# A change to a kernel

A Trainium2 kernel in raw Bass. Each change is traced through the code before it is run; then its result is given, and at the end why.

## The inputs

The reference program's inputs, by name, type and shape:

~~~text
x: float32 [2, 256, 256]
ctx_768: float32 [2, 4096, 192]
mask_BxS_bf1: bool [2, 256]
mask_BxS2_bf1: bool [2, 4096]
L0_xattn_Wq: float32 [256, 256]
L0_xattn_bq: float32 [256]
L0_xattn_Wk: float32 [192, 256]
L0_xattn_bk: float32 [256]
L0_xattn_Wv: float32 [192, 256]
L0_xattn_bv: float32 [256]
L0_xattn_Wo: float32 [256, 256]
L0_xattn_bo: float32 [256]
L0_attn_Uq: float32 [8, 32, 32]
L0_attn_Vq: float32 [8, 32, 32]
L0_attn_bq: float32 [8, 32]
L0_attn_Uk: float32 [8, 32, 32]
L0_attn_Vk: float32 [8, 32, 32]
L0_attn_bk: float32 [8, 32]
L0_attn_Uv: float32 [8, 32, 32]
L0_attn_Vv: float32 [8, 32, 32]
L0_attn_bv: float32 [8, 32]
L0_ffn_gate_w: float32 [16, 256]
L0_ffn_w1: float32 [16, 256, 128]
L0_ffn_w3: float32 [16, 256, 128]
L0_ffn_w2: float32 [16, 128, 256]
L1_xattn_Wq: float32 [256, 128]
L1_xattn_Wk: float32 [192, 128]
L1_xattn_Wv: float32 [192, 256]
L1_xattn_W_film_in: float32 [256, 512]
L1_xattn_b_film_in: float32 [512]
L1_xattn_W_film_out: float32 [256, 512]
L1_xattn_b_film_out: float32 [512]
L1_xattn_g_norm_in: float32 [256]
L1_xattn_b_norm_in: float32 [256]
L1_xattn_g_norm_out: float32 [256]
L1_xattn_b_norm_out: float32 [256]
L1_xattn_g_ffn: float32 [256]
L1_xattn_b_ffn: float32 [256]
L1_xattn_W1: float32 [256, 1024]
L1_xattn_b1: float32 [1024]
L1_xattn_W2: float32 [1024, 256]
L1_xattn_b2: float32 [256]
L1_xattn_log_dt: float32 [256]
L1_xattn_A_re: float32 [256, 64]
L1_xattn_A_im: float32 [256, 64]
L1_xattn_C_re: float32 [256, 64]
L1_xattn_C_im: float32 [256, 64]
L1_xattn_D_skip: float32 [256]
L1_xattn_mod_gate: float32 []
L1_attn_W_Q: float32 [8, 256, 32]
L1_attn_W_K: float32 [8, 256, 32]
L1_attn_W_V: float32 [8, 256, 32]
L1_attn_W_G: float32 [256, 256]
L1_attn_W_O: float32 [256, 256]
L1_attn_gn_weight: float32 [256]
L1_attn_gn_bias: float32 [256]
L1_ffn_W: float32 [32, 256, 256]
L1_ffn_b: float32 [32, 256]
L1_ffn_ids: int32 [8]
L1_ffn_weights: float32 [8]
~~~

## The kernel

This version passes the check below. Parts that the changes do not touch are left out, as marked.

~~~python
import math
import numpy as np
import concourse.bass as bass
from concourse import mybir
F32 = mybir.dt.float32
BF16 = mybir.dt.bfloat16
F32R = mybir.dt.float32r
I32 = mybir.dt.int32
U8 = mybir.dt.uint8
BYTES = {F32: 4, F32R: 4, BF16: 2, I32: 4, U8: 1}
ALU = mybir.AluOpType
ACT = mybir.ActivationFunctionType
AX = mybir.AxisListType
P = 128
D = 256
DC = 192
DCM = DC - P
NB = 2
S = 256
T = NB * S
NT = T // P
# ... lines 22 to 32 left out
NROW = NSTK * D0 + 1
EPS = 1e-5
class Flag:
    def __init__(self, sem, base):
        self.sem, self.base, self.n = sem, base, 0
    def up(self, ins, by=1):
        self.n += by
        return ins.then_inc(self.sem, by)
    def at(self, n):
        return self.sem, self.base + n
class Steps:
    def __init__(self, eng, own):
        self.eng, self.own, self.last = eng, own, None
    def do(self, ins, flag=None):
        flag = flag or self.own
        flag.up(ins)
        self.last = flag
    def wait(self):
        if self.last:
            self.eng.wait_ge(*self.last.at(self.last.n))
    def then(self, ins, flag=None):
        self.do(ins, flag)
        self.wait()
def constants():
    w = 2 * np.pi * (np.arange(S)[None, :] + 0.5) * np.arange(S)[:, None] / (2 * S)
    dft = np.stack([np.cos(w), np.sin(w), np.cos(w).T / S, np.sin(w).T / S]).astype(np.float32)
# ... lines 59 to 61 left out
    scale = base ** (pos / base_len)
# ... lines 63 to 65 left out
    tabs = []
# ... lines 67 to 71 left out
def build(nc, ins, out):
    pe, act, dve, pool, sp = nc.tensor, nc.scalar, nc.vector, nc.gpsimd, nc.sync
    END = nc.sbuf_usable_end // 32 * 32
    marks, flags, idle = [], [], []
    spot = [-(-nc.sbuf_base // 32) * 32]
    def sb(name, shape, dt=F32):
        size = -(-math.prod(shape[1:]) * BYTES[dt] // 32) * 32
        spot[0] += size
        assert spot[0] <= END, (name, spot[0] - END)
        return nc.alloc_sbuf_tensor_at(name, shape, dt, offset=spot[0] - size)
    def phase_begins(at=None):
        marks.append(spot[0])
        spot[0] = spot[0] if at is None else at
        flags.append([])
    def phase_ends():
        nc.all_engine_barrier()
        spot[0] = marks.pop()
        idle.extend((f.sem, f.base + f.n) for f in flags.pop())
    def flag(name):
        f = Flag(*idle.pop(0)) if idle else Flag(nc.alloc_semaphore(name), 0)
        flags[-1].append(f)
        return f
    def run(*programs):
        with nc.allow_non_contiguous_dma(reason="short vectors and small transposed weights"):
            for program in programs:
                program()
    def row(name):
        return ins[name].rearrange("(a n) -> a n", a=1)
    def halves(name):
        return ins[name].rearrange("(k p) n -> p k n", p=P)
    phase_begins()
    bank = nc.alloc_psum_tensor("bank", [P, 8, 512], F32)
    ident = sb("ident", [P, P])
    identb = sb("identb", [P, P], BF16)
    ones = sb("ones", [P, 512])
# ... lines 107 to 109 left out
    xT = sb("xT", [P, 2, T])
# ... lines 111 to 115 left out
    ln_var, ln_root, ln_made = flag("ln_var"), flag("ln_root"), flag("ln_made")
    turned, xT_made = flag("turned"), flag("xT_made")
    proj_made, x_added = flag("proj_made"), flag("x_added")
    vec = Steps(dve, flag("vec"))
# ... lines 120 to 129 left out
        ident_made.up(pool.affine_select(out=ident[:, :], in_=ident[:, :], compare_op=ALU.not_equal, fill=1.0,
                                         base=0, pattern=[[-1, P]], channel_multiplier=1))
    run(start_sync, start_pool, start_vector)
    def norm_stats(src):
        for i in range(NT):
            vec.do(dve.bn_stats(stats[:, i, :], src[:, i, :]))
        vec.wait()
        for i in range(NT):
            vec.do(dve.bn_aggr(mv[:, i, :], stats[:, i, :]))
        vec.wait()
# ... lines 140 to 152 left out
    def turn_tensor(src, banks=(0, 1)):
        for kt in range(2):
# ... lines 155 to 157 left out
    def turn_scalar(k, banks=(0, 1)):
        for kt in range(2):
            act.wait_ge(*turned.at(2 * k + kt + 1))
# ... lines 161 to 179 left out
    spot[0] = END - 8 * 32 * (LA + LB) * 4
    Ap = [sb(f"Ap{c}", [P, 4, LA, 32]) for c in "ri"]
    Bp = [sb(f"Bp{c}", [P, 4, LB, 32]) for c in "ri"]
    spot[0] = below
# ... lines 184 to 190 left out
    s4_in, wch_made, s4_turned, s4T_made, rabs_made = (flag(n) for n in (
        "s4_in", "wch_made", "s4_turned", "s4T_made", "rabs_made"))
# ... lines 193 to 214 left out
        for dst, src in zip(wch, (are, aim)):
# ... lines 216 to 226 left out
        for k, src in enumerate(s4_src):
# ... lines 228 to 234 left out
        for k, dst in enumerate(s4_dst):
# ... lines 236 to 283 left out
        for name, at, n in WEIGHTS:
# ... lines 285 to 317 left out
            s4_in.up(act.dma_start(tile[:, :, :], ins["L1_xattn_" + n].rearrange("(t p) n -> p t n", p=P)), 16)
# ... lines 319 to 418 left out
    def keys_tensor():
# ... lines 420 to 428 left out
        def turn_tokens(kt):
            if kt == 0:
                pe.wait_ge(*ln_made.at(4))
# ... lines 432 to 478 left out
    NP_, HALF_P = NH // 2, P // 2
# ... lines 480 to 611 left out
    def heads_tensor():
        def max_step(p, u):
# ... lines 614 to 622 left out
            for a in range(2):
                rows = slice(HALF_P * a, HALF_P * a + NROW)
# ... lines 625 to 643 left out
        def scores(p, j):
            at = UNITS * p + 2 * j
            if j == 0:
                pe.wait_ge(*max_read.at(place[p, "rows"] + 1))
            if at >= 2:
                pe.wait_ge(*p_made.at(at - 1))
            for c in range(2):
                k0 = (2 * j + c) * P
                for a in range(2):
                    rows = slice(HALF_P * a, HALF_P * a + NROW)
# ... lines 654 to 679 left out
        for at in range(place[1, LEAD - 1] + 1):
# ... lines 681 to 771 left out
    HA, DA = 8, 32
# ... lines 773 to 802 left out
    def low_tensor():
# ... lines 804 to 812 left out
        pe.wait_ge(*ln_made.at(4 * 2))
# ... lines 814 to 867 left out
    def low_scalar():
# ... lines 869 to 872 left out
        for k in range(2):
            act.wait_ge(*low_up.at(2 + k + 1))
            if k == 0:
                act.wait_ge(*lowb_in.at(48))
                act.wait_ge(*lowq_scaled.at(1))
                qk_made[1].up(act.activation(qk["q"][:, 1, :], bank[:, 6, :], ACT.Identity, bias=lowb[:, 0, 1:2],
                                          scale=float(DA) ** -0.5))
            else:
                qk_made[1].up(act.activation(qk["k"][:, 1, :], bank[:, 7, :], ACT.Identity, bias=lowb[:, 1, 1:2]))
        for i in range(NT):
            act.wait_ge(*mA_made.at(i + 1))
            for m in range(2):
                if i:
                    act.wait_ge(*sA_turned.at(2 * i + m - 1))
                for h in range(4):
                    sA_made.up(act.activation(sA[:, 4 * m + h, :], bank[:, h, m * S:(m + 1) * S], ACT.Exp,
                                              bias=mA[:, 4 * m + h:4 * m + h + 1]))
    def low_vector():
# ... lines 891 to 895 left out
        vec.wait()
# ... lines 897 to 899 left out
        for k, c in enumerate("qk"):
# ... lines 901 to 924 left out
        def divide(u):
# ... lines 926 to 929 left out
            vec.then(dve.tensor_tensor(oA[:, :, :], o[:, :, 0:DA],
                                       rA[:, :].rearrange("p (h a) -> p h a", a=1).to_broadcast([P, 4, DA]), ALU.mult), oA_read)
# ... lines 932 to 941 left out
    run(low_pool, low_sync, low_vector, low_scalar, low_tensor)
    phase_ends()
    NE, FI, TOP, PAD = 16, 128, 4, 4
    phase_begins()
# ... lines 946 to 955 left out
    gate = [sb(f"gate{j}", [P, T]) for j in range(2)]
    hid = [sb(f"hid{j}", [P, T]) for j in range(2)]
    w_in = [flag(f"w_in{i}") for i in range(4)]
    gate_in, gw_turned, gwT_made, lg_made, nm_made, prob_made, gu_made, gate_done, hid_done, y_made, y_added = (
        flag(n) for n in ("gate_in", "gw_turned", "gwT_made", "lg_made", "nm_made", "prob_made", "gu_made", "gate_done",
                          "hid_done", "y_made", "y_added"))
    def moe_sync():
        gate_in.up(sp.dma_start(gwr[:, :], ins["L0_ffn_gate_w"]), 16)
        for e in range(NE):
            if e >= 4:
                sp.wait_ge(*y_made.at(e - 3))
            for k, w in enumerate((ins["L0_ffn_w1"], ins["L0_ffn_w3"])):
                w_in[e % 4].up(sp.dma_start(w13[e % 4][:, k, :, :], w[e].rearrange("(k p) i -> p k i", p=P)), 16)
            w_in[e % 4].up(sp.dma_start(w2e[e % 4][:, :], ins["L0_ffn_w2"][e]), 16)
    def moe_tensor():
        pe.wait_ge(*ln_made.at(4 * 3))
        turn_tensor(tokens_of(xn))
        pe.wait_ge(*gate_in.at(16))
        for kt in range(2):
            t = pe.transpose(bank[:, 2, kt * NE:(kt + 1) * NE], gwr[:, kt * P:(kt + 1) * P], ident[0:NE, 0:NE])
# ... lines 976 to 978 left out
        for i in range(NT):
            for kt in range(2):
                t = pe.matmul(bank[:, 3, i * NE:(i + 1) * NE], xT[:, kt, i * P:(i + 1) * P], gwT[:, kt, :],
                              start=(kt == 0), stop=(kt == 1))
        lg_made.up(t)
        def up(e):
            j = e % 2
            pe.wait_ge(*w_in[e % 4].at(48 * (e // 4 + 1)))
            if e >= 2:
                pe.wait_ge(*hid_done.at(e - 1))
            for k in range(2):
                for kt in range(2):
                    t = pe.matmul(bank[:, 2 * j + k, :], w13[e % 4][:, k, kt, :], xT[:, kt, :], start=(kt == 0), stop=(kt == 1))
            gu_made.up(t)
# ... lines 993 to 1007 left out
    def moe_scalar():
# ... lines 1009 to 1011 left out
        for i in range(NT):
            prob_made.up(act.activation(prob[:, i, 0:NE], lg[:, i, :], ACT.Exp, bias=nm[:, i:i + 1], accum_out=den[:, i:i + 1]))
# ... lines 1014 to 1018 left out
    def moe_vector():
# ... lines 1020 to 1026 left out
        for k in range(PAD):
            vec.do(dve.memset(prob[:, :, NE + k:NE + k + 1], -1.0 - k))
        vec.then(dve.reciprocal(den[:, :], den[:, :]))
        for i in range(NT):
            vec.do(dve.tensor_scalar(prob[:, i, 0:NE], prob[:, i, 0:NE], den[:, i:i + 1], None, ALU.mult))
        vec.wait()
        for i in range(NT):
            vec.do(dve.max(best[:, i, :], prob[:, i, :]))
        vec.wait()
        for k in range(PAD):
            vec.do(dve.memset(best[:, :, TOP + k:TOP + k + 1], -1.0 - k))
        vec.wait()
        for i in range(NT):
            vec.do(dve.match_replace(rest[:, i, :], best[:, i, :], prob[:, i, :], 0.0))
        vec.then(dve.tensor_reduce(den[:, :], best[:, :, 0:TOP], AX.X, ALU.add))
        vec.do(dve.reciprocal(den[:, :], den[:, :]))
        vec.then(dve.tensor_tensor(weight[:, :, :], prob[:, :, 0:NE], rest[:, :, 0:NE], ALU.subtract))
        for i in range(NT):
            vec.do(dve.tensor_scalar(weight[:, i, :], weight[:, i, :], den[:, i:i + 1], None, ALU.mult))
        vec.wait()
# ... lines 1047 to 1066 left out
    run(moe_sync, moe_vector, moe_scalar, moe_tensor)
    phase_ends()
    H1, D1, KTOP = 4, 32, 32
    phase_begins()
    xt = sb("xt", [P, NT, D])
    xh = sb("xh", [P, NT, D])
    c0T = [sb("c0T1", [P, T]), sb("c0T2", [DCM, T])]
    Kf = sb("Kf", [P, 2, 2, D])
    phase_begins()
    tabs = sb("tabs", [P, 4, 2, S])
    KT = sb("KT", [P, 2, D])
    wq1 = sb("wq1", [P, 2, P])
    m8 = sb("m8", [NB, S2], U8)
# ... lines 1080 to 1085 stand in the diff
    wq1_in, mask_in, tabs_in, q1_made, q1_split, q1_stored, mrow_made = (flag(n) for n in (
        "wq1_in", "mask_in", "tabs_in", "q1_made", "q1_split", "q1_stored", "mrow_made"))
    K_made, kst_act, kst_dve, K_stored, KT_in, Kf_made, Kf_copied = (flag(n) for n in (
        "K_made", "kst_act", "kst_dve", "K_stored", "KT_in", "Kf_made", "Kf_copied"))
# ... lines 1090 to 1095 stand in the diff
        for b in range(NB):
            q1_stored.up(sp.dma_start(q1_parts_d[b * P:(b + 1) * P, :, :], q1p[:, :, b * S:(b + 1) * S]), 16)
        sp.wait_ge(*mrow_made.at(1))
        q1_stored.up(sp.dma_start(mask_d, mrow[:, :]), 16)
        sp.wait_ge(*kst_act.at(4))
        sp.wait_ge(*kst_dve.at(4))
        for q in range(4):
            for t in range(2):
                at = t * P + q * 32
                K_stored.up(sp.dma_start(K_d.rearrange("(a b) d -> b a d", b=LB)[:, :, at:at + 32],
# ... lines 1106 to 1112 stand in the diff
        pe.wait_ge(*wq1_in.at(16))
        pe.wait_ge(*xT_made.at(10))
        for kt in range(2):
            t = pe.matmul(bank[:, 2, :], wq1[:, kt, :], xT[:, kt, :], start=(kt == 0), stop=(kt == 1))
        q1_made.up(t)
        pe.wait_ge(*powers_made.at(1))
        for t_ in range(2):
            hs = slice(t_ * NSTATE, (t_ + 1) * NSTATE)
            for g in range(32):
                at = (t_ * 32 + g) * LA
                for c in range(2):
                    for q in range(4):
# ... lines 1125 to 1130 stand in the diff
        pe.wait_ge(*kst_dve.at(4))
        for c in range(2):
            for ft in range(2):
                for lt in range(2):
                    t = pe.matmul(bank[:, 4 + c, ft * D:(ft + 1) * D], tabs[:, c, lt, ft * P:(ft + 1) * P], KT[:, lt, :],
                                  start=(lt == 0), stop=(lt == 1))
            Kf_made.up(t)
    kp = bank[:, 4:8, :].rearrange("p c n -> p (c n)").rearrange("p (t g a) -> p t g a", t=2, g=32)
    def prep_scalar():
        norm_scalar(3)
        turn_scalar(4)
        norm_scalar(4)
        act.wait_ge(*K_made.at(1))
# ... lines 1144 to 1149 stand in the diff
    def prep_vector():
        norm_vector(xt, x)
        vec.wait()
        norm_vector(xh, xt)
        dve.wait_ge(*q1_made.at(1))
        vec.then(dve.tensor_scalar(q1f[:, :], bank[:, 2, :], 1.0 / math.sqrt(D1), None, ALU.mult))
        split3_vector(lambda k: q1p[:, k, :], q1f[:, :], q1r[:, :], q1_split)
        dve.wait_ge(*mask_in.at(16))
        mrow_made.up(dve.tensor_scalar(mrow[:, :], m8[:, :], 1e18, -1e18, ALU.mult, ALU.add))
        dve.wait_ge(*K_made.at(1))
# ... lines 1160 to 1167 stand in the diff
    NG = S2 // GC
    HALF = S2 // 2
    NQ = 8
# ... lines 1171 to 1180 stand in the diff
    spare = sb("spare", [P, S2])
    below = sb("below", [P, S2], BF16)
    minus = sb("minus", [P, P], BF16)
    cand = sb("cand", [P, NG, 8])
    cleft = sb("cleft", [P, NG * 8])
# ... lines 1186 to 1192 left out
    cn = [sb(f"cn{j}", [P, 4, DC]) for j in range(2)]
    aT = [xT[:, j, :].rearrange("p (c q) -> p c q", c=4) for j in range(2)]
    c0 = xn[:, :, 0:DC]
    tm8 = sb("tm8", [P, NT], U8)
    tmask = sb("tmask", [P, NT])
    ctxn_d = ins["ctx_768"].rearrange("b (c p) d -> b p c d", p=P)
# ... lines 1199 to 1202 left out
    s_made, s_taken, sel, over_made, over_summed, over_in, exact, picked = (flag(n) for n in (
        "s_made", "s_taken", "sel", "over_made", "over_summed", "over_in", "exact", "picked"))
# ... lines 1205 to 1213 left out
    LATE = NTL - 2
    def turns(s):
        return int(2 <= s < NTL + 2), int(s + 1 < NTL)
# ... lines 1217 to 1220 left out
    def nth_cut(t, k):
        return pieces_before(t + 2) + sum(turns(t + 2)) * k
# ... lines 1223 to 1225 left out
    def best_sync():
        def load_keys(b, h):
            if b:
                sp.wait_ge(*s_made.at(nth_cut(H1 + h, 3) + 1))
            kd = k1_parts_d[b * P + h * D1:b * P + (h + 1) * D1, :, :]
            for s, part in enumerate((0, 1, 2, 0)):
# ... lines 1232 to 1234 left out
        mask1_in.up(sp.dma_start(mq[0:2 * NB, :], mask_d.rearrange("b (a n) -> (b a) n", a=2)), 16)
        qd = q1_parts_d.rearrange("(m d) s q -> d m s q", d=D1)
        for s, part in enumerate((0, 0, 0, 2)):
# ... lines 1238 to 1242 left out
        tm_in.up(sp.dma_start(tm8[:, :], ins["mask_BxS_bf1"].rearrange("b (t p) -> p (b t)", p=P)), 16)
        next_keys = {2: 0, 4: 1, 7: 2, 10: 3}
        for at in range(NQ * NGRP):
            if at in next_keys:
                load_keys(1, next_keys[at])
# ... lines 1248 to 1253 stand in the diff
            q = slice(qt * P, (qt + 1) * P)
            b0 = 2 * (nth % 3)
            if nth >= 3:
                pe.wait_ge(*s_taken.at(nth - 2))
            keys = [slice((2 * k + c) * 512, (2 * k + c + 1) * 512) for c in range(2)]
# ... lines 1259 to 1266 left out
            s_made.up(m)
# ... lines 1268 to 1272 left out
        def cut_score(t, k):
            pe.wait_ge(*below_made.at(4 * t + k + 1))
            piece(t, k, nth_cut(t, k), True)
        def sum_over(t):
# ... lines 1277 to 1280 left out
            over_summed.up(pe.matmul(bank[0:1, 6, 0:1], over[:, :], ones[:, 0:1], start=True, stop=True))
        def turn_quad(grp, n):
# ... lines 1283 to 1289 left out
            pe.wait_ge(*over_in.at(min(NTL, 4 * grp + 6 + (n >= 2) + (n >= 5))))
            for c in range(4):
                k0 = (4 * n + c) * P
                m = pe.transpose(bank[:, 6, c * P:(c + 1) * P], total[grp % 3][:, k0:k0 + P], ident[:, :])
            total_turned.up(m)
        def weigh_quad(grp, n):
# ... lines 1296 to 1300 left out
            for c in range(4):
                m = pe.matmul(bank[:, 7, grp % 2 * 256:grp % 2 * 256 + DC], aT[at % 2][:, c, :], cn[at % 2][:, c, :],
                              start=(n == 0 and c == 0), stop=(n == NQ - 1 and c == 3))
            c0_made.up(m)
        pe.wait_ge(*consts_made.at(2 * NB + 1))
# ... lines 1306 to 1309 left out
        for s in range(NTL + 2):
            for k in range(4):
                if s >= 2:
                    cut_score(s - 2, k)
                if s + 1 < NTL:
                    score(s + 1, k)
                if k == 0 and 1 <= s <= NTL:
# ... lines 1317 to 1328 left out
        for k, (lo, n) in enumerate(((0, P), (P, DCM))):
            for i in range(NT):
                if k == 0:
                    pe.wait_ge(*c0_masked.at(i + 1))
                m = pe.transpose(bank[0:n, 4 + k, i * P:(i + 1) * P], c0[:, i, lo:lo + n], ident[:, :])
            c0_turned.up(m)
    def best_scalar():
        def copy_scores(t, k):
            nth = nth_piece(t, k)
            b0 = 2 * (nth % 3)
            act.wait_ge(*s_made.at(nth + 1))
# ... lines 1340 to 1343 left out
            s_taken.up(act.copy(home(t)[:, k * 1024:(k + 1) * 1024], bank[:, b0:b0 + 2, :].rearrange("p c n -> p (c n)")))
        def sum_best(t):
            j = t % 2
            act.wait_ge(*picked.at(t + 1))
            e_summed.up(act.activation(etop[:, :], top[j][:, :], ACT.Exp, bias=ntop[:, j:j + 1], accum_out=ssum[:, j:j + 1]))
        def log_sum(t):
            j = t % 2
            act.wait_ge(*e_summed.at(t + 1))
            lsum_made.up(act.activation(lsum[:, j:j + 1], ssum[:, j:j + 1], ACT.Ln, scale=float(H1)))
        def exp_bias(t):
            j = t % 2
            act.wait_ge(*lsum_made.at(t + 1))
            ebias_made.up(act.activation(ebias[:, j:j + 1], lsum[:, j:j + 1], ACT.Identity, bias=ntop[:, j:j + 1], scale=-1.0))
        def mark_below(t, k):
            if t:
                act.wait_ge(*s_made.at(nth_cut(t - 1, k) + 1))
            part = slice(k * 1024, (k + 1) * 1024)
            below_made.up(act.activation(below[:, part], home(t)[:, part], ACT.Relu, bias=steep_thr[:, t % 2:t % 2 + 1],
                                         scale=-STEEP))
        def exps(t, k):
            nth = nth_cut(t, k)
# ... lines 1365 to 1367 left out
            act.wait_ge(*s_made.at(nth + 1))
            s_taken.up(act.activation(home(t)[:, k * 1024:(k + 1) * 1024], bank[:, b0:b0 + 2, :].rearrange("p c n -> p (c n)"),
                                      ACT.Exp, bias=ebias[:, t % 2:t % 2 + 1]))
        def copy_quad(grp, n):
# ... lines 1372 to 1375 left out
            aT_made.up(act.copy(xT[:, at % 2, :], bank[:, 6, :]))
# ... lines 1377 to 1379 left out
        for s in range(NTL + 2):
            for k in range(4):
                if s >= 2:
                    exps(s - 2, k)
                if s + 1 < NTL:
                    copy_scores(s + 1, k)
                if 1 <= s <= NTL:
# ... lines 1387 to 1397 left out
        for k, n in enumerate((P, DCM)):
            act.wait_ge(*c0_turned.at(k + 1))
            c0T_made.up(act.copy(c0T[k][:, :], bank[0:n, 4 + k, :]))
    def best_vector():
# ... lines 1402 to 1406 left out
        def take8(dst, src, left, done):
            dve.wait_ge(*done.at(done.n))
            done.up(dve.max(dst, src))
            dve.wait_ge(*done.at(done.n))
            done.up(dve.match_replace(left, dst, src, LOW))
# ... lines 1412 to 1445 left out
        def add_late(t, k):
            part = slice(k * 1024, (k + 1) * 1024)
            dve.wait_ge(*s_taken.at(nth_cut(t, k) + 1))
# ... lines 1449 to 1453 left out
        def copy_c0(grp):
# ... lines 1455 to 1457 left out
            c0_copied.up(dve.tensor_copy(c0[:, grp, :], bank[:, 7, grp % 2 * 256:grp % 2 * 256 + DC]))
            dve.wait_ge(*c0_copied.at(grp + 1))
            c0_masked.up(dve.tensor_scalar(c0[:, grp, :], c0[:, grp, :], tmask[:, grp:grp + 1], None, ALU.mult))
        for r in range(2 * NB):
            consts_made.up(dve.tensor_copy(pick[r][:, :], identb[:, r:r + 1].to_broadcast([P, P])))
# ... lines 1463 to 1465 left out
        for s in range(NTL + 2):
            for k in range(4):
                if s < NTL:
                    candidates(s, k)
                if k == 0 and 1 <= s <= NTL:
                    over_to_sbuf(s - 1)
                if k == (s < NTL) and 1 <= s <= NTL:
                    settle(s - 1)
                if s >= NTL:
                    add_late(s - 2, k)
            if s < NTL:
# ... lines 1477 to 1480 left out
    def best_pool():
# ... lines 1482 to 1484 left out
        for t in range(LATE):
# ... lines 1486 to 1488 left out
            for k in range(4):
                part = slice(k * 1024, (k + 1) * 1024)
                pool.wait_ge(*s_taken.at(nth_cut(t, k) + 1))
                if added.n >= 4:
                    pool.wait_ge(*added.at(added.n - 3))
# ... lines 1494 to 1648 stand in the diff
    NQD = 2 * NB
    KA = 8
    phase_begins()
    wr_ = {c: sb(f"wr_{c}", [P, 2, D]) for c in "QKVGO"}
    wsw = {c: sb(f"wsw_{c}", [P, 2, D]) for c in "QK"}
    rtab = sb("rtab", [P, 4, 2, S])
    rmask = sb("rmask", [P, 3, P])
    gnv = sb("gnv", [P, 2, D])
    qkr = {c: sb(f"qkr_{c}", [P, 2, T]) for c in "QK"}
    rtmp = sb("rtmp", [P, T])
# ... lines 1659 to 1681 left out
    def ret_sync():
        for c in "QKV":
            for k in range(2):
                ret_in.up(sp.dma_start(wr_[c][:, k, :].rearrange("p (h e) -> p h e", h=HR),
                                       ins["L1_attn_W_" + c][:, k * P:(k + 1) * P, :].rearrange("h p e -> p h e")), 16)
        for c in "GO":
            ret_in.up(sp.dma_start(wr_[c][:, :, :], halves("L1_attn_W_" + c)), 16)
        for k in range(4):
            ret_in.up(sp.dma_start(rtab[:, k, :, :], ins["rotary"][k].rearrange("(t p) n -> p t n", p=P)), 16)
        for k, n in enumerate(("weight", "bias")):
            ret_in.up(sp.dma_start(gnv[:, k, :], row("L1_attn_gn_" + n).to_broadcast([P, D])), 16)
        ids_in.up(sp.dma_start(ids[:, :], row("L1_ffn_ids")), 16)
        ids_in.up(sp.dma_start(wts[:, :], row("L1_ffn_weights").to_broadcast([P, KA])), 16)
        sp.wait_ge(*ids_in.at(32))
        for k in range(KA):
            a = sp.value_load(ids[0:1, k:k + 1], min_val=0, max_val=31)
            wsel_in.up(sp.dma_start(wsel[:, k, :, :], ins["L1_ffn_W"][bass.ds(a, 1), :, :]
                                    .rearrange("a (t p) d -> p (a t) d", p=P)), 16)
            wsel_in.up(sp.dma_start(bsel[:, k, :], ins["L1_ffn_b"][bass.ds(a, 1), :]), 16)
# ... lines 1701 to 1703 left out
    def ret_pool():
# ... lines 1705 to 1711 left out
        for k, dst in enumerate((gnw, gnb)):
            gn_made.up(pool.tensor_tensor(dst[:, :, :], gr[:, :, :], gnv[:, k:k + 1, :].to_broadcast([P, NT, D]), ALU.mult))
    def ret_tensor():
        pe.wait_ge(*ln_made.at(4 * 8))
# ... lines 1716 to 1719 left out
        for n, c in enumerate("QK"):
            for m in range(2):
                if n:
                    pe.wait_ge(*rot_done.at(m + 1))
                for k, w in enumerate((wr_[c], wsw[c])):
                    for kt in range(2):
                        t = pe.matmul(bank[:, 2 * m + k, :], w[:, kt, m * P:(m + 1) * P], xT[:, kt, :],
                                      start=(kt == 0), stop=(kt == 1))
                rot_made.up(t)
        for i in range(NT):
            for k, c in enumerate("VG"):
                for kt in range(2):
                    t = pe.matmul(bank[:, 4 + i, k * D:(k + 1) * D], xT[:, kt, i * P:(i + 1) * P], wr_[c][:, kt, :],
                                  start=(kt == 0), stop=(kt == 1))
            vg_made.up(t)
        def scores(n):
# ... lines 1736 to 1738 left out
            for lo, w, at in ((0, 2 * P, 0), (P, P, 2 * P)):
                for h in range(4):
                    r = slice(h * DR, (h + 1) * DR)
                    t = pe.matmul(bank[:, h, at:at + w], qkr["K"][r, m, b * S + lo:b * S + lo + P],
                                  qkr["Q"][r, m, b * S + lo:b * S + lo + w], start=True, stop=True)
            r_scored.up(t)
        def weigh(n):
            b, m = n // 2, n % 2
            pe.wait_ge(*r_masked.at(n + 1))
            for h in range(4):
                cols = slice((4 * m + h) * DR, (4 * m + h + 1) * DR)
                s = sR[n % 2]
                vv = [vr[:, b * 2 + kt, cols] for kt in range(2)]
# ... lines 1752 to 1764 left out
        for kt in range(2):
            for ot in range(2):
                t = pe.transpose(bank[:, 2 + kt, ot * P:(ot + 1) * P], wmix[:, ot, kt * P:(kt + 1) * P], ident[:, :])
            mix_turned.up(t)
        pe.wait_ge(*yr_made.at(NB))
        turn_tensor(lambda i, kt: flat(yr, i)[:, kt * P:(kt + 1) * P])
        pe.wait_ge(*xT_made.at(16))
        project_tensor(xT, wr_["O"], None, 4)
        pe.wait_ge(*ln_made.at(4 * 9))
# ... lines 1774 to 1776 left out
        project_tensor(xT, wmT, bmix[0:1, :], 4)
    def ret_scalar():
        norm_scalar(7)
        turn_scalar(6)
        for i in range(NT):
            act.wait_ge(*vg_made.at(i + 1))
            vg_copied.up(act.copy(vr[:, i, :], bank[:, 4 + i, 0:D]))
            vg_copied.up(act.activation(gr[:, i, :], bank[:, 4 + i, D:2 * D], ACT.Silu))
        act.preload_act_table_set("sqrt_and_others")
        for b in range(NB):
            act.wait_ge(*r_weighed.at(2 * (b + 1)))
            yr_copied.up(act.copy(yr[:, 2 * b:2 * b + 2, :, :].rearrange("p t h d -> p t (h d)"), bank[:, 4 + 2 * b:6 + 2 * b, 0:D]))
            act.wait_ge(*gv_made.at(b + 1))
            gv_root.up(act.sqrt(gv[:, 2 * b:2 * b + 2, :], gv[:, 2 * b:2 * b + 2, :]))
        for kt in range(2):
            act.wait_ge(*mix_turned.at(kt + 1))
            wmT_made.up(act.copy(wmT[:, kt, :], bank[:, 2 + kt, 0:D]))
# ... lines 1794 to 1796 left out
    def ret_vector():
# ... lines 1798 to 1816 left out
        for n, c in enumerate("QK"):
            for m in range(2):
                dve.wait_ge(*rot_made.at(2 * n + m + 1))
                ctab, stab = (rtab[:, 2 * n + k, m:m + 1, :].to_broadcast([P, NB, S]) for k in range(2))
                turned_q, raw_c, raw_s, part = (a.rearrange("p (b s) -> p b s", b=NB) for a in (
# ... lines 1822 to 1827 left out
        for n in range(NQD):
# ... lines 1829 to 1831 left out
            r_masked.up(dve.tensor_tensor(sR[n % 2][:, :, :, :].rearrange("p h c q -> p h (c q)"), bank[:, 0:4, 0:3 * P],
                                          rmask[:, :, :].rearrange("p (a c) q -> p a (c q)", a=1).to_broadcast([P, 4, 3 * P]),
# ... lines 1834 to 1856 left out
        vec.wait()
# ... lines 1858 to 1881 left out
~~~

## The check

Each version is built for the chip and then run in the instruction-level simulator with its race detector on. The run must end, and the outputs must be finite and agree with the reference within bounds. A version can fail by a data race, a semaphore race, a deadlock, NaN or inf, wrong values, a read of memory that it has not written, or a refusal by the build. The simulator fills memory that was never written with NaN and refuses most reads of bytes that still belong to an earlier tile.

## Change 1, to the kernel above

~~~diff
--- before.py
+++ after.py
@@ -1080,6 +1080,14 @@
     mrow = sb("mrow", [NB, S2], BF16)
     q1f, q1r, q1p = sb("q1f", [P, T]), sb("q1r", [P, T]), sb("q1p", [P, 3, T], BF16)
     kst = sb("kst", [P, LA, 2, 32])
+    wv1, wv2 = sb("wv1", [P, D]), sb("wv2", [DCM, D])
+    film = sb("film", [P, 2, 2, 2 * D])
+    wvT = sb("wvT", [P, 2, DC])
+    wvf1, wvf2 = sb("wvf1", [P, 2, 2 * D]), sb("wvf2", [DCM, 2, 2 * D])
+    norm_in = sb("norm_in", [P, 2, D])
+    wvf_d = nc.dram_tensor("wvf_d", [DC, 2, 2 * D], F32).ap()
+    film_in, wv_turned, wvT_made, wvf_made, wvf_copied, wvf_stored, norm_in_in = (flag(n) for n in (
+        "film_in", "wv_turned", "wvT_made", "wvf_made", "wvf_copied", "wvf_stored", "norm_in_in"))
     mask_d = nc.dram_tensor("mask_d", [NB, S2], BF16).ap()
     q1_parts_d = nc.dram_tensor("q1_parts_d", [NB * P, 3, S], BF16).ap()
     K_d = nc.dram_tensor("K_d", [S, D], F32).ap()
@@ -1090,6 +1098,12 @@
     def prep_sync():
         wq1_in.up(sp.dma_start(wq1[:, :, :], halves("L1_xattn_Wq")), 16)
         mask_in.up(sp.dma_start(m8[:, :], ins["mask_BxS2_bf1"]), 16)
+        film_in.up(sp.dma_start(wv1[:, :], ins["L1_xattn_Wv"][0:P, :]), 16)
+        film_in.up(sp.dma_start(wv2[:, :], ins["L1_xattn_Wv"][P:DC, :]), 16)
+        for k, n in enumerate(("in", "out")):
+            film_in.up(sp.dma_start(film[:, k, :, :], halves("L1_xattn_W_film_" + n)), 16)
+        for k, n in enumerate(("g_norm_in", "b_norm_in")):
+            norm_in_in.up(sp.dma_start(norm_in[:, k, :], row("L1_xattn_" + n).to_broadcast([P, D])), 16)
         for k in range(2):
             tabs_in.up(sp.dma_start(tabs[:, k, :, :], ins["dft"][k].rearrange("(t p) n -> p t n", p=P)), 16)
         sp.wait_ge(*q1_split.at(1))
@@ -1106,7 +1120,11 @@
                                          kst[32 * q:32 * q + LB, :, t, :]), 16)
         sp.wait_ge(*K_stored.at(16 * 8))
         KT_in.up(sp.dma_start(KT[:, :, :], K_d.rearrange("(t p) d -> p t d", p=P)), 16)
+        sp.wait_ge(*wvf_copied.at(4))
+        wvf_stored.up(sp.dma_start(wvf_d[0:P], wvf1[:, :, :]), 16)
+        wvf_stored.up(sp.dma_start(wvf_d[P:DC], wvf2[:, :, :]), 16)
         sp.wait_ge(*q1_stored.at(48))
+        sp.wait_ge(*wvf_stored.at(32))
     def prep_tensor():
         pe.wait_ge(*ln_made.at(4 * 4))
         turn_tensor(tokens_of(xt))
@@ -1125,6 +1143,20 @@
                         t = pe.matmul(bank[32 * q:32 * q + LB, 4 + at // 512, at % 512:at % 512 + LA],
                                       Bp[c][hs, q, :, g], Ap[c][hs, q, :, g], start=(c == 0), stop=(c == 1))
         K_made.up(t)
+        pe.wait_ge(*film_in.at(64))
+        for kt in range(2):
+            pe.transpose(bank[:, 3, kt * DC:kt * DC + P], wv1[:, kt * P:(kt + 1) * P], ident[:, :])
+            t = pe.transpose(bank[:, 3, kt * DC + P:(kt + 1) * DC], wv2[:, kt * P:(kt + 1) * P], ident[0:DCM, 0:DCM])
+        wv_turned.up(t)
+        pe.wait_ge(*wvT_made.at(1))
+        for rows, at, n in ((slice(0, P), 0, 0), (slice(P, DC), P, 1)):
+            for k in range(2):
+                if n:
+                    pe.wait_ge(*wvf_copied.at(k + 1))
+                for kt in range(2):
+                    t = pe.matmul(bank[0:rows.stop - rows.start, k, :], wvT[:, kt, rows], film[:, k, kt, :],
+                                  start=(kt == 0), stop=(kt == 1))
+                wvf_made.up(t)
         pe.wait_ge(*KT_in.at(16))
         pe.wait_ge(*tabs_in.at(32))
         pe.wait_ge(*kst_act.at(4))
@@ -1144,6 +1176,12 @@
         for q in range(4):
             rows = slice(32 * q, 32 * q + LB)
             kst_act.up(act.copy(kst[rows, :, 0, :].rearrange("p a g -> p g a"), kp[rows, 0, :, :]))
+        act.wait_ge(*wv_turned.at(1))
+        wvT_made.up(act.copy(wvT[:, :, :].rearrange("p k c -> p (k c)"), bank[:, 3, 0:2 * DC]))
+        for n, (dst, rows) in enumerate(((wvf1, P), (wvf2, DCM))):
+            for k in range(2):
+                act.wait_ge(*wvf_made.at(2 * n + k + 1))
+                wvf_copied.up(act.copy(dst[:, k, :], bank[0:rows, k, :]))
         for c in range(2):
             act.wait_ge(*Kf_made.at(c + 1))
             Kf_copied.up(act.copy(Kf[:, c, :, :].rearrange("p f d -> p (f d)"), bank[:, 4 + c, :]))
@@ -1160,8 +1198,13 @@
         for q in range(4):
             rows = slice(32 * q, 32 * q + LB)
             kst_dve.up(dve.tensor_copy(kst[rows, :, 1, :].rearrange("p a g -> p g a"), kp[rows, 1, :, :]))
+        dve.wait_ge(*norm_in_in.at(32))
+        for i in range(NT):
+            vec.then(dve.tensor_tensor(xh[:, i, :], xh[:, i, :], norm_in[:, 0, :], ALU.mult))
+            vec.then(dve.tensor_tensor(xh[:, i, :], xh[:, i, :], norm_in[:, 1, :], ALU.add))
     run(prep_sync, prep_vector, prep_scalar, prep_tensor)
     phase_ends()
+    film_in, tabs_in, vecs_in, ff_in, ff2_in = (flag(n) for n in ("film_in", "tabs_in", "vecs_in", "ff_in", "ff2_in"))
     phase_begins()
     NTL, NGRP = NB * 2 * H1, NB * 2
     GC = 128
@@ -1171,10 +1214,26 @@
     NEX = 10
     LOW = -3e38
     STEEP = 2.0 ** 66
+    HID = 4 * D
+    MT = HID // P
+    NAMES = ("g_norm_out", "b_norm_out", "D_skip", "b2")
+    beneath = spot[0]
+    tabs = sb("film_tabs", [P, 4, 2, S])
+    wvf1, wvf2 = sb("wvf1_", [P, 2, 2 * D]), sb("wvf2_", [DCM, 2, 2 * D])
+    gb = sb("gb", [P, 2, 2 * D])
+    vecs = sb("vecs", [P, len(NAMES), D])
+    mgate = sb("mgate", [P, 1])
+    W1 = sb("W1", [P, 2, HID])
+    W2 = sb("W2", [P, MT, D])
+    b1 = sb("b1", [P, MT])
+    gcol = sb("gcol", [P, 2, 2])
+    ahead_top = spot[0]
+    spot[0] = beneath
     K1s = sb("K1s", [P, H1, S2], BF16)
     qA = sb("qA", [P, NB * H1, S], BF16)
     mq = sb("mq", [P, S2 // 2], BF16)
     qB = sb("qB", [P, NB * H1, S], BF16)
+    assert ahead_top <= spot[0], (ahead_top, spot[0])
     pick = [sb(f"pick{r}", [P, P], BF16) for r in range(2 * NB)]
     total = [sb(f"total{i}", [P, S2]) for i in range(3)]
     work = [sb(f"work{i}", [P, S2]) for i in range(3)]
@@ -1248,6 +1307,21 @@
             if at >= 2:
                 sp.wait_ge(*c0_made.at(at - 1))
             cn_in[at % 2].up(sp.dma_start(cn[at % 2][:, :, :], ctxn_d[at // (2 * NQ)][:, at % NQ * 4:at % NQ * 4 + 4, :]), 16)
+        sp.wait_ge(*s_made.at(nth_cut(NTL - 1, 3) + 1))
+        film_in.up(sp.dma_start(wvf1[:, :, :], wvf_d[0:P]), 16)
+        film_in.up(sp.dma_start(wvf2[:, :, :], wvf_d[P:DC]), 16)
+        film_in.up(sp.dma_start(mgate[:, :], ins["L1_xattn_mod_gate"].rearrange("(a n) -> a n", a=1).to_broadcast([P, 1])), 16)
+        for k, n in enumerate(("in", "out")):
+            film_in.up(sp.dma_start(gb[:, k, :], row("L1_xattn_b_film_" + n).to_broadcast([P, 2 * D])), 16)
+        for k in range(4):
+            tabs_in.up(sp.dma_start(tabs[:, k, :, :], ins["dft"][k].rearrange("(t p) n -> p t n", p=P)), 16)
+        for k, n in enumerate(NAMES):
+            vecs_in.up(sp.dma_start(vecs[:, k, :], row("L1_xattn_" + n).to_broadcast([P, D])), 16)
+        ff_in.up(sp.dma_start(W1[:, :, :], halves("L1_xattn_W1")), 16)
+        for k, n in enumerate(("g_ffn", "b_ffn")):
+            ff_in.up(sp.dma_start(gcol[:, k, :], ins["L1_xattn_" + n].rearrange("(k p) -> p k", p=P)), 16)
+        ff_in.up(sp.dma_start(b1[:, :], ins["L1_xattn_b1"].rearrange("(k p) -> p k", p=P)), 16)
+        ff2_in.up(sp.dma_start(W2[:, :, :], halves("L1_xattn_W2")), 16)
     def best_tensor():
         def piece(t, k, nth, cut):
             b, qt, h = t // 8, t // H1 % 2, t % H1
@@ -1494,155 +1568,140 @@
                 added.up(pool.tensor_tensor(acc[:, part], acc[:, part], home(t)[:, part], ALU.add))
     run(best_sync, best_pool, best_vector, best_scalar, best_tensor)
     phase_ends()
-    HID = 4 * D
-    MT = HID // P
-    NAMES = ("g_norm_in", "b_norm_in", "g_norm_out", "b_norm_out", "g_ffn", "b_ffn", "D_skip")
     phase_begins()
-    tabs = sb("film_tabs", [P, 4, 2, S])
-    wv1, wv2 = sb("wv1", [P, D]), sb("wv2", [DCM, D])
-    film = sb("film", [P, 2, 2, 2 * D])
-    bfilm = sb("bfilm", [1, 2, 2 * D])
-    vecs = sb("vecs", [P, 7, D])
-    mgate = sb("mgate", [P, 1])
-    W1 = sb("W1", [P, 2, HID])
-    W2 = sb("W2", [P, MT, D])
-    b1 = sb("b1", [P, MT])
-    b2 = sb("b2", [1, D])
-    ctT = sb("ctT", [P, 2, T])
     mod = sb("mod", [P, 2, NT, 2 * D])
-    Xf = sb("Xf", [P, 2, 2, NB, D])
     Yf = sb("Yf", [P, 2, 2, NB, D])
-    tmpf = sb("tmpf", [P, NB, D])
+    tmpf = sb("tmpf", [P, 2, NB, D])
+    xd = sb("xd", [P, NT, D])
     xt2 = sb("xt2", [P, NT, D])
     ffh = sb("ffh", [P, MT, T])
+    W1g = sb("W1g", [P, 2, HID])
+    b1g = sb("b1g", [P, MT])
     VEC = {n: vecs[:, k, :] for k, n in enumerate(NAMES)}
-    film_tabs_in = flag("film_tabs_in")
-    film_in, vecs_in, ff_in, ct_made, ctT_made, mod_made, mod_copied, xh_made = (flag(n) for n in (
-        "film_in", "vecs_in", "ff_in", "ct_made", "ctT_made", "mod_made", "mod_copied", "xh_made"))
-    Xf_made, Xf_copied, Yf_made, y_back, hf_made, ff_up, ffh_made, ff_down = (flag(n) for n in (
-        "Xf_made", "Xf_copied", "Yf_made", "y_back", "hf_made", "ff_up", "ffh_made", "ff_down"))
-    def film_sync():
-        film_in.up(sp.dma_start(wv1[:, :], ins["L1_xattn_Wv"][0:P, :]), 16)
-        film_in.up(sp.dma_start(wv2[:, :], ins["L1_xattn_Wv"][P:DC, :]), 16)
-        film_in.up(sp.dma_start(mgate[:, :], ins["L1_xattn_mod_gate"].rearrange("(a n) -> a n", a=1).to_broadcast([P, 1])), 16)
-        for k, n in enumerate(("in", "out")):
-            film_in.up(sp.dma_start(film[:, k, :, :], halves("L1_xattn_W_film_" + n)), 16)
-            film_in.up(sp.dma_start(bfilm[:, k, :], row("L1_xattn_b_film_" + n)), 16)
-        for k in range(4):
-            film_tabs_in.up(sp.dma_start(tabs[:, k, :, :], ins["dft"][k].rearrange("(t p) n -> p t n", p=P)), 16)
-        for k, n in enumerate(NAMES):
-            vecs_in.up(sp.dma_start(vecs[:, k, :], row("L1_xattn_" + n).to_broadcast([P, D])), 16)
-        ff_in.up(sp.dma_start(W1[:, :, :], halves("L1_xattn_W1")), 16)
-        ff_in.up(sp.dma_start(W2[:, :, :], halves("L1_xattn_W2")), 16)
-        ff_in.up(sp.dma_start(b2[:, :], row("L1_xattn_b2")), 16)
-        ff_in.up(sp.dma_start(b1[:, :], ins["L1_xattn_b1"].rearrange("(k p) -> p k", p=P)), 16)
+    gb_made, mod_made, mod_taken, xh_made, b1_made, b1_done, W1g_made = (flag(n) for n in (
+        "gb_made", "mod_made", "mod_taken", "xh_made", "b1_made", "b1_done", "W1g_made"))
+    Xf_made, Xf_read, Yf_made, y_back, ff_up, ffh_made, ff_down = (flag(n) for n in (
+        "Xf_made", "Xf_read", "Yf_made", "y_back", "ff_up", "ffh_made", "ff_down"))
     def film_tensor():
-        pe.wait_ge(*film_in.at(16 * 7))
-        for m in range(2):
-            pe.matmul(bank[:, m, :], wv1[:, m * P:(m + 1) * P], c0T[0][:, :], start=True, stop=False)
-            ct_made.up(pe.matmul(bank[:, m, :], wv2[:, m * P:(m + 1) * P], c0T[1][:, :], start=False, stop=True))
-        pe.wait_ge(*ctT_made.at(2))
-        for k in range(2):
-            if k:
-                pe.wait_ge(*mod_copied.at(NT))
+        def modulations(k):
             for i in range(NT):
-                for kt in range(2):
-                    pe.matmul(bank[:, 4 + i, :], ctT[:, kt, i * P:(i + 1) * P], film[:, k, kt, :], start=(kt == 0), stop=False)
-                mod_made.up(pe.matmul(bank[:, 4 + i, :], ones[0:1, 0:P], bfilm[0:1, k, :], start=False, stop=True))
+                if k:
+                    pe.wait_ge(*mod_taken.at(i + 1))
+                pe.matmul(bank[:, 4 + i, :], c0T[0][:, i * P:(i + 1) * P], wvf1[:, k, :], start=True, stop=False)
+                mod_made.up(pe.matmul(bank[:, 4 + i, :], c0T[1][:, i * P:(i + 1) * P], wvf2[:, k, :], start=False, stop=True))
+        pe.wait_ge(*film_in.at(16 * 5))
+        modulations(0)
+        pe.wait_ge(*ff_in.at(16 * 4))
+        for m in range(MT):
+            for kt in range(2):
+                t = pe.matmul(bank[:, 3, m:m + 1], W1[:, kt, m * P:(m + 1) * P], gcol[:, 1, kt:kt + 1], start=(kt == 0), stop=(kt == 1))
+        b1_made.up(t)
         xhv = xh[:, :, :].rearrange("p (b t) d -> p t b d", b=NB)
-        pe.wait_ge(*xh_made.at(1))
-        pe.wait_ge(*film_tabs_in.at(64))
-        for c in range(2):
-            for ft in range(2):
+        pe.wait_ge(*tabs_in.at(64))
+        pe.wait_ge(*b1_done.at(1))
+        pe.wait_ge(*xh_made.at(NT))
+        for ft in range(2):
+            for c in range(2):
                 for lt in range(2):
-                    t = pe.matmul(bank[:, c * 2 + ft, :], tabs[:, c, lt, ft * P:(ft + 1) * P], xhv[:, lt, :, :],
+                    t = pe.matmul(bank[:, 2 * ft + c, :], tabs[:, c, lt, ft * P:(ft + 1) * P], xhv[:, lt, :, :],
                                   start=(lt == 0), stop=(lt == 1))
-                Xf_made.up(t)
-        pe.wait_ge(*Yf_made.at(4))
-        for nt in range(2):
-            for k, (c, ft) in enumerate(((0, 0), (0, 1), (1, 0), (1, 1))):
-                t = pe.matmul(bank[:, nt, :], tabs[:, 2 + c, ft, nt * P:(nt + 1) * P],
-                              Yf[:, c, ft, :, :].rearrange("p b d -> p (b d)"), start=(k == 0), stop=(k == 3))
+            Xf_made.up(t)
+        modulations(1)
+        for ft in range(2):
+            pe.wait_ge(*Yf_made.at(2 * (ft + 1)))
+            for nt in range(2):
+                for c in range(2):
+                    t = pe.matmul(bank[:, nt, :], tabs[:, 2 + c, ft, nt * P:(nt + 1) * P],
+                                  Yf[:, c, ft, :, :].rearrange("p b d -> p (b d)"), start=(ft == 0 and c == 0), stop=(ft == 1 and c == 1))
         y_back.up(t)
-        pe.wait_ge(*hf_made.at(NT))
+        pe.wait_ge(*ln_made.at(4 * 7))
         turn_tensor(tokens_of(xh), banks=(2, 3))
-        pe.wait_ge(*ff_in.at(64))
+        pe.wait_ge(*W1g_made.at(2))
+        pe.wait_ge(*ff2_in.at(16))
         pe.wait_ge(*xT_made.at(12))
-        for m in range(MT):
+        def up(m):
             if m >= 2:
                 pe.wait_ge(*ffh_made.at(m - 1))
             for kt in range(2):
-                t = pe.matmul(bank[:, 2 + m % 2, :], W1[:, kt, m * P:(m + 1) * P], xT[:, kt, :], start=(kt == 0), stop=(kt == 1))
+                t = pe.matmul(bank[:, 2 + m % 2, :], W1g[:, kt, m * P:(m + 1) * P], xT[:, kt, :], start=(kt == 0), stop=(kt == 1))
             ff_up.up(t)
-        pe.wait_ge(*ffh_made.at(MT))
-        pe.wait_ge(*mod_copied.at(2 * NT))
-        for i in range(NT):
-            for m in range(MT):
-                pe.matmul(bank[:, 4 + i, 0:D], ffh[:, m, i * P:(i + 1) * P], W2[:, m, :], start=(m == 0), stop=False)
-            ff_down.up(pe.matmul(bank[:, 4 + i, 0:D], ones[0:1, 0:P], b2[0:1, :], start=False, stop=True))
+        up(0)
+        for m in range(MT):
+            if m + 1 < MT:
+                up(m + 1)
+            pe.wait_ge(*ffh_made.at(m + 1))
+            for i in range(NT):
+                t = pe.matmul(bank[:, 4 + i, 0:D], ffh[:, m, i * P:(i + 1) * P], W2[:, m, :], start=(m == 0), stop=(m == MT - 1))
+                if m == MT - 1:
+                    ff_down.up(t)
     def film_scalar():
-        for m in range(2):
-            act.wait_ge(*ct_made.at(m + 1))
-            ctT_made.up(act.copy(ctT[:, m, :], bank[:, m, :]))
-        act.wait_ge(*film_in.at(16 * 7))
-        for k in range(2):
-            for i in range(NT):
-                act.wait_ge(*mod_made.at(NT * k + i + 1))
-                mod_copied.up(act.activation(mod[:, k, i, :], bank[:, 4 + i, :], ACT.Copy, scale=mgate[:, 0:1]))
-        for c in range(2):
-            for ft in range(2):
-                act.wait_ge(*Xf_made.at(2 * c + ft + 1))
-                Xf_copied.up(act.copy(Xf[:, c, ft, :, :].rearrange("p b d -> p (b d)"), bank[:, c * 2 + ft, :]))
         norm_scalar(5)
         turn_scalar(5, banks=(2, 3))
-        act.wait_ge(*ff_in.at(64))
+        act.wait_ge(*b1_done.at(1))
         for m in range(MT):
             act.wait_ge(*ff_up.at(m + 1))
-            ffh_made.up(act.activation(ffh[:, m, :], bank[:, 2 + m % 2, :], ACT.Gelu, bias=b1[:, m:m + 1]))
+            ffh_made.up(act.activation(ffh[:, m, :], bank[:, 2 + m % 2, :], ACT.Gelu, bias=b1g[:, m:m + 1]))
         norm_scalar(6)
     def film_vector():
-        def affine(dst, src, g, b, i):
-            vec.then(dve.tensor_tensor(dst[:, i, :], src[:, i, :], VEC[g], ALU.mult))
-            vec.then(dve.tensor_tensor(dst[:, i, :], dst[:, i, :], VEC[b], ALU.add))
-        def modulate(dst, k, i):
-            vec.then(dve.scalar_tensor_tensor(dst[:, i, :], mod[:, k, i, 0:D], 1.0, dst[:, i, :], ALU.add, ALU.mult))
-            vec.then(dve.tensor_tensor(dst[:, i, :], dst[:, i, :], mod[:, k, i, D:2 * D], ALU.add))
-        dve.wait_ge(*vecs_in.at(16 * 7))
-        dve.wait_ge(*mod_copied.at(2 * NT))
-        for i in range(NT):
-            affine(xh, xh, "g_norm_in", "b_norm_in", i)
-            modulate(xh, 0, i)
-        xh_made.up(dve.tensor_copy(tmpf[:, 0, 0:1], xh[:, 0, 0:1]))
-        dve.wait_ge(*Xf_copied.at(4))
+        def take(k, i):
+            dve.wait_ge(*mod_made.at(NT * k + i + 1))
+            vec.then(dve.scalar_tensor_tensor(mod[:, k, i, :], bank[:, 4 + i, :], mgate[:, 0:1], gb[:, k, :], ALU.mult, ALU.add),
+                     mod_taken)
+        dve.wait_ge(*film_in.at(16 * 5))
+        for k in range(2):
+            vec.do(dve.tensor_scalar(gb[:, k, :], gb[:, k, :], mgate[:, 0:1], None, ALU.mult))
+        vec.wait()
+        vec.then(dve.tensor_scalar(gb[:, :, 0:D], gb[:, :, 0:D], 1.0, None, ALU.add))
+        for i in range(NT):
+            take(0, i)
+            vec.then(dve.tensor_tensor(xh[:, i, :], mod[:, 0, i, 0:D], xh[:, i, :], ALU.mult))
+            vec.then(dve.tensor_tensor(xh[:, i, :], xh[:, i, :], mod[:, 0, i, D:2 * D], ALU.add), xh_made)
+        dve.wait_ge(*b1_made.at(1))
+        b1_done.up(dve.tensor_tensor(b1g[:, :], bank[:, 3, 0:MT], b1[:, :], ALU.add))
+        for kt in range(2):
+            W1g_made.up(dve.tensor_scalar(W1g[:, kt, :], W1[:, kt, :], gcol[:, 0, kt:kt + 1], None, ALU.mult))
+        dve.wait_ge(*vecs_in.at(16 * len(NAMES)))
         for ft in range(2):
             kb = [Kf[:, c, ft:ft + 1, :].to_broadcast([P, NB, D]) for c in range(2)]
-            Xc, Xs = (Xf[:, c, ft, :, :] for c in range(2))
-            for c, (a0, a1, op) in enumerate(((kb[0], kb[1], ALU.subtract), (kb[1], kb[0], ALU.add))):
-                vec.then(dve.tensor_tensor(Yf[:, c, ft, :, :], Xc, a0, ALU.mult))
-                vec.then(dve.tensor_tensor(tmpf[:, :, :], Xs, a1, ALU.mult))
-                vec.then(dve.tensor_tensor(Yf[:, c, ft, :, :], Yf[:, c, ft, :, :], tmpf[:, :, :], op), Yf_made)
+            Xc, Xs = (bank[:, 2 * ft + c, :].rearrange("p (b d) -> p b d", b=NB) for c in range(2))
+            dve.wait_ge(*Xf_made.at(ft + 1))
+            if ft:
+                vec.wait()
+            vec.do(dve.tensor_tensor(Yf[:, 0, ft, :, :], Xc, kb[0], ALU.mult))
+            vec.do(dve.tensor_tensor(tmpf[:, 0, :, :], Xs, kb[1], ALU.mult))
+            vec.do(dve.tensor_tensor(Yf[:, 1, ft, :, :], Xc, kb[1], ALU.mult))
+            Xf_read.up(dve.tensor_tensor(tmpf[:, 1, :, :], Xs, kb[0], ALU.mult))
+            vec.wait()
+            dve.wait_ge(*Xf_read.at(ft + 1))
+            vec.do(dve.tensor_tensor(Yf[:, 0, ft, :, :], Yf[:, 0, ft, :, :], tmpf[:, 0, :, :], ALU.subtract), Yf_made)
+            vec.do(dve.tensor_tensor(Yf[:, 1, ft, :, :], Yf[:, 1, ft, :, :], tmpf[:, 1, :, :], ALU.add), Yf_made)
+        for i in range(NT):
+            take(1, i)
+            vec.do(dve.tensor_tensor(xd[:, i, :], xh[:, i, :], VEC["D_skip"], ALU.mult))
+            vec.do(dve.tensor_tensor(xt[:, i, :], xt[:, i, :], mod[:, 1, i, D:2 * D], ALU.add))
+        vec.wait()
         dve.wait_ge(*y_back.at(1))
         for i in range(NT):
             b, nt = i // 2, i % 2
-            vec.then(dve.tensor_tensor(xh[:, i, :], xh[:, i, :], VEC["D_skip"], ALU.mult))
-            vec.then(dve.tensor_tensor(xh[:, i, :], bank[:, nt, b * D:(b + 1) * D], xh[:, i, :], ALU.add))
-            modulate(xh, 1, i)
-            vec.then(dve.tensor_tensor(xt2[:, i, :], xh[:, i, :], xt[:, i, :], ALU.add))
+            vec.then(dve.tensor_tensor(xd[:, i, :], bank[:, nt, b * D:(b + 1) * D], xd[:, i, :], ALU.add))
+            vec.then(dve.tensor_tensor(xd[:, i, :], xd[:, i, :], mod[:, 1, i, 0:D], ALU.mult))
+            vec.then(dve.tensor_tensor(xt2[:, i, :], xd[:, i, :], xt[:, i, :], ALU.add))
         norm_vector(xh, xt2)
+        for i in range(NT):
+            vec.do(dve.tensor_tensor(xt2[:, i, :], xt2[:, i, :], VEC["b2"], ALU.add))
+            vec.do(dve.tensor_tensor(x[:, i, :], x[:, i, :], VEC["b_norm_out"], ALU.add))
         vec.wait()
         for i in range(NT):
-            vec.then(dve.tensor_tensor(xh[:, i, :], xh[:, i, :], VEC["g_ffn"], ALU.mult))
-            vec.then(dve.tensor_tensor(xh[:, i, :], xh[:, i, :], VEC["b_ffn"], ALU.add), hf_made)
-        for i in range(NT):
             dve.wait_ge(*ff_down.at(i + 1))
-            vec.then(dve.tensor_tensor(xt2[:, i, :], bank[:, 4 + i, 0:D], xt2[:, i, :], ALU.add))
+            vec.do(dve.tensor_tensor(xt2[:, i, :], bank[:, 4 + i, 0:D], xt2[:, i, :], ALU.add))
+        vec.wait()
         dve.wait_ge(*xT_made.at(12))
         norm_vector(xh, xt2)
         vec.wait()
         for i in range(NT):
-            affine(xh, xh, "g_norm_out", "b_norm_out", i)
+            vec.then(dve.tensor_tensor(xh[:, i, :], xh[:, i, :], VEC["g_norm_out"], ALU.mult))
             vec.then(dve.tensor_tensor(x[:, i, :], x[:, i, :], xh[:, i, :], ALU.add))
-    run(film_sync, film_vector, film_scalar, film_tensor)
+    run(film_vector, film_scalar, film_tensor)
     phase_ends()
     phase_ends()
     HR, DR = 8, 32
~~~

### Trace

1. The hunks in order.
- Prep allocations: `wv1`, `wv2`, `film`, `wvT`, `wvf1`, `wvf2`, `norm_in`, DRAM `wvf_d`, and seven flags.
- `prep_sync`: four loads on `film_in`, two on `norm_in_in`, two stores of `wvf`, and a final wait on `wvf_stored`.
- `prep_tensor`: transposes into bank 3, then matmuls into banks 0 and 1.
- `prep_scalar`: the copies out of those banks. `prep_vector`: the affine on `xh`.
- Five flags made between phases. In the best phase, the film inputs are laid at `beneath`, under `K1s`/`qA`/`mq`/`qB`, with an assert on `ahead_top`.
- `best_sync`: the film loads at its tail.
- Film phase: buffers `mod`, `Yf`, `tmpf`, `xd`, `xt2`, `ffh`, `W1g`, `b1g`; all its programs are rewritten and `film_sync` is dropped.

2. Prep PSUM. Bank 3 receives columns 0..383 (`2 * DC`), below 512. `wv2` is [64, 256] and its identity is `ident[0:DCM, 0:DCM]`, which fits. Banks 0 and 1 were last used by `turn_tensor(tokens_of(xt))`; `pe.wait_ge(*xT_made.at(10))` precedes the new matmuls, so the ScalarE copies are done. The second row group waits `wvf_copied.at(k + 1)`: bank 0 after copy 1, bank 1 after copy 2. Closed.

3. Prep counts. `film_in` receives 2 + 2 loads = 64, and PE waits 64. `norm_in_in` receives 32, and DVE waits 32. `wvf_made` reaches 4, and ScalarE waits 1..4. `sp.wait_ge(*wvf_copied.at(4))` stands after the `KT_in` issue, so K stores do not wait for the new matmuls. ScalarE reaches `wv_turned` after its `kst` copies, and PE reaches the transposes after `K_made`. No cycle arises. `wvf_stored.at(32)` before the barrier covers the DRAM read of the next phase.

4. Does the `xh` affine race with the norm? The affine follows the norm on DVE with several waited `vec.then` steps between. The last lines of `norm_vector` are left out, so its final flag cannot be checked. This stays a small open point.

5. Rebinding. `film_in`, `tabs_in`, `tabs`, `wvf1` and `wvf2` are rebound only after `run(prep_sync, ...)` has executed its closures. The new flags belong to the outer phase, which ends after film. Closed.

6. Early loads over the key buffers. Bytes above `beneath`: `film_tabs` 0..8191, `wvf1_` 8192..12287, `wvf2_` 12288..16383, `gb` 16384..20479, `vecs` 20480..24575, `mgate` 24576..24607, `W1` to 32799, `W2` to 40991, `b1` and `gcol` to 41055. `K1s` 32768 + 4096 + 4096 + 4096 = 45056, so the assert holds. The loads wait `s_made.at(nth_cut(NTL - 1, 3) + 1)`, the last cut piece of the last tile, and matmuls complete in program order. The helpers' bodies are partly left out, but the printed index is the last one. Closed on the printed lines.

7. Where do the film phase's own buffers start? Best ends with `phase_ends()`, which does `spot[0] = marks.pop()`. The mark was stored by the `phase_begins()` before `NTL, NGRP = ...`, and `beneath = spot[0]` is that same value. The film phase then opens with the unchanged context line `phase_begins()`, where `at` is None, so `spot[0]` stays at `beneath`. `ahead_top` appears only in the assert. Hence `mod` [P, 2, 4, 512] F32 occupies 0..16383: exactly `film_tabs`, `wvf1_` and `wvf2_`. `Yf` takes 16384..24575, which is `gb` and `vecs`. `tmpf`, 24576..28671, covers `mgate` and the start of `W1`. `sb` tests only `END`, so the build raises nothing here.

8. Are those overlapping accesses ordered? The table loads are issued by `tabs_in.up(sp.dma_start(tabs[:, k, :, :], ...), 16)` at the tail of `best_sync`. SP does not wait for them, and the engine barrier in `phase_ends` does not wait for the semaphores of these SP loads. The Trainium skill's DMA page says that only the full semaphore increment shows the data landed, and that DMAs are not completed in issue order; waiting on `film_in` therefore says nothing of `tabs_in`.
DVE waits `film_in.at(80)`, then in `take(0, 0)` waits `mod_made` 1 and writes `mod[:, 0, 0, :]`, bytes 0..2047, which are `film_tabs[:, 0, :, :]`. PE before `mod_made` 1 has waited only `film_in`. Its `tabs_in.at(64)` wait comes later, after `modulations(0)`. Nothing orders the DMA's write with the DVE write. This is a write-write race on the first film trip.

9. Later trips. `take(0, 0..3)` covers 0..8191, so all of the tables are overwritten before PE reads them for the DFT, ordered by `xh_made.at(NT)`; those values would be wrong. `take(1, 1)` writes 10240..12287, which is `wvf1_[:, 1, :]`, after `mod_made` 6. PE's matmuls for i = 2 and 3 read that slice and wait only `mod_taken` 3 and 4, reached in the k = 0 trips. That is a second race. The Yf writes also destroy `vecs`: `Yf[:, 1, 0]`, 20480..22527, replaces `VEC["g_norm_out"]` and `VEC["b_norm_out"]`.

10. PE waits further on. `pe.wait_ge(*ln_made.at(4 * 7))` stands before `turn_tensor(tokens_of(xh), banks=(2, 3))`. The printed pairs are `norm_scalar(3)` with `4 * 4` and `norm_scalar(7)` with `4 * 8`. By that numbering the film's first norm, `norm_scalar(5)`, gives 4 * 6 = 24, and 28 comes only from norm 6. Norm 6 follows `ff_down`, which PE issues after this wait. ScalarE in `turn_scalar(5, ...)` waits for PE's turn, and DVE waits `ff_down.at(1)`. The counts point to a deadlock; the increment inside `norm_vector` is left out, but four per norm fits every printed constant.

11. Remaining film places. `film_in` receives wvf1, wvf2, mgate and two gb loads: 5, matching `16 * 5`. `ff_in` receives W1, two gcol and b1: 4, matching. `ff2_in` 16 and `vecs_in` 16 * 4 match. Bank 3 holds the b1 columns, and PE waits `b1_done.at(1)` before the DFT reuses it. `W1g` and `mod` reads are waited. The instructions have at most one PSUM tensor input. These close.

12. Ranking. The overlap of step 7 gives a race at `take(0, 0)`, before PE reaches the wait of step 10. The race detector works on ordering, so it is met on every schedule, and it precedes both the wrong DFT values and the suspected deadlock. The forecast is a data race between the `film_tabs` load and the DVE write to `mod`; the deadlock is the main rival if races are reported only after the run.

Verdict before the run: it fails with a data race (chance of passing: 3 in 100).

### Result

The version failed with a data race.

~~~text
RaceCondition: Single-core race (core 0)
WRITE(mod_14461) without proper synchronization with prior op WRITE(film_tabs_10479) that updates kparts_out1 to 432, but this WRITE only waited on kparts_out1 >= 416. The prior op is SDMA packets on HWDGE queue of SP (qSPDynamicHW) engines 0,1,2,3,4,5,6,7,8,9,10,11,12,13,14,15 (#660 on engine 0).
Prior Instruction I-10638 :  SP DMACopy out=[dt.float32@film_tabs_10479_set:[[2048, 128], [256, 2], [1, 256]]] in=[dt.float32@in_dft_set:[[256, 128], [32768, 2], [1, 256]]] queue=qSPDynamicHW mode=Copy oob_is_err=True cce_op=AluOpType.bypass single_packet=False ant_dge_precooked=True  update:S[kparts_out1]+=16
Current Instruction I-14476 : DVE TensorScalarPtr wait:S[s4_in]>=213 out=[dt.float32@mod_14461_set:[[4096, 128], [1, 512]]] in=[dt.float32@bank_set+2048:[[4096, 128], [1, 512]], dt.float32@mgate_10484_set:[[1, 128], [1, 1]], dt.float32@gb_10482_set:[[1024, 128], [1, 512]]] op0=AluOpType.mult reverse0=False op1=AluOpType.add reverse1=False apply_transpose=False is_tensor_scalar_addr=False is_scalar_tensor_tensor=True is_tensor_tensor_scan=False negate_second_output=False  update:S[wch_made]++1
~~~

## Trying a fix

Steps 7 and 8 found it: I-10638 loads `film_tabs` and raises `kparts_out1` to 432; I-14476, `take(0, 0)`, writes `mod` there, ordered only past 416. The film buffers must start at `ahead_top`. Step 10's count, 28 where 24 is due, needs mending too.

~~~diff
--- before.py
+++ after.py
@@ -1569,5 +1569,5 @@
     run(best_sync, best_pool, best_vector, best_scalar, best_tensor)
     phase_ends()
-    phase_begins()
+    phase_begins(at=ahead_top)
     mod = sb("mod", [P, 2, NT, 2 * D])
     Yf = sb("Yf", [P, 2, 2, NB, D])
@@ -1615,5 +1615,5 @@
                                   Yf[:, c, ft, :, :].rearrange("p b d -> p (b d)"), start=(ft == 0 and c == 0), stop=(ft == 1 and c == 1))
         y_back.up(t)
-        pe.wait_ge(*ln_made.at(4 * 7))
+        pe.wait_ge(*ln_made.at(4 * 6))
         turn_tensor(tokens_of(xh), banks=(2, 3))
         pe.wait_ge(*W1g_made.at(2))
~~~

With `at=ahead_top`, `mod` through `b1g` lie above every early load; 41088 plus 61472 bytes stay well below what the best phase takes with `K1s`, `total` and `work`. PE then waits for 24, which `norm_scalar(5)` should bring before `ff_down`. The remaining risk is the left-out body of `norm_vector`, on which four increments per norm rest, and a rounding or ordering fault in the rewritten film that the race hid. Chance of passing: 88 in 100.

The patched version passed the check.

The pass confirms that the patched version runs clean with both hunks; neither was run alone, so the change to `4 * 6`, which rests on left-out increments in `norm_vector`, is not proven, and nothing was run on a chip. The patch cures the overlap and keeps every preload; it gives up only the reuse of space below `ahead_top`. The forecast's "41088" should be 41056; the space argument still holds.

## Why change 1 failed

The rule is in the Trainium skill's DMA page: only the full semaphore increment of a DMA shows that its data has landed; the `film_in` loads are issued before the table loads, so a wait on `film_in` cannot stand for one on `tabs_in`. Before the change, `tabs` and `mod` were allocated in one phase, so their bytes were disjoint. A chip would be harmed: even with the load landed, the `take` writes replace the DFT tables before PE reads them.

The trace in hindsight. Steps 7 and 8 decided it.

Step 10's deadlock rested on the left-out increments of `norm_vector`, and the hang itself was not run. The patched version waits for `4 * 6` there and passes, which fits a count of 24 after the film's first norm but does not prove that 28 would have hung. Step 9's overwritten tables, `wvf1_` race and lost `vecs` were not run either, and the new base removes them all. Step 8's remark that the barrier does not await these SP loads was unproved there; the message bears it out. Steps 4 and 6 leaned on left-out lines; the check of the patched version reported nothing there.

To carry over. When a change preloads buffers for a later phase into space under the current one, check that the later phase's own buffers keep clear of those bytes for as long as the preloaded data is still to be read. Any write over them must be ordered after the load's completion, for instance by a wait for the full count of its own semaphore, and after the last read of the data.
